# Attention head order through the value product, the packed context and the output projection weights

A Trainium2 kernel in raw Bass, reviewed for correctness before it was run.

## The reference

~~~python
import numpy as np
import jax
import jax.numpy as jnp
def _softmax(x, axis=-1):
    return jax.nn.softmax(x, axis=axis)
def _gelu(x):
    return jax.nn.gelu(x, approximate=True)
def _silu(x):
    return jax.nn.silu(x)
def _sigmoid(x):
    return jax.nn.sigmoid(x)
def _layernorm(x, axis=-1, eps=1e-05):
    m = jnp.mean(x, axis=axis, keepdims=True)
    v = jnp.var(x, axis=axis, keepdims=True)
    return (x - m) / jnp.sqrt(v + eps)
def _scatter_add(tgt, idx, src, axis=0):
    return tgt.at[idx].add(src)
def _segment_sum(src, seg, n):
    return jax.ops.segment_sum(src, seg, n)
kernel_name = 'mk_decoder_postln_d1_seqx_r4_8337d4'
def setup_inputs(seed: int=0):
    np.random.seed(seed)
    _w = jnp.asarray
    def _rec_inputs():
        import jax
        import jax.numpy as jnp
        _rk = jax.random.key(seed)
        x = 7.22e-05 + 1 * jax.random.normal(jax.random.fold_in(_rk, 1), (16, 256, 256), jnp.float32)
        _lenS = 256 - jax.random.randint(jax.random.fold_in(_rk, 7), (16,), 0, max(1, 256 // 4) + 1, jnp.int32)
        _lenS2 = 256 - jax.random.randint(jax.random.fold_in(_rk, 8), (16,), 0, max(1, 256 // 4) + 1, jnp.int32)
        _ctx_1024P = jax.random.normal(jax.random.fold_in(_rk, 11), (16, 16, 256), jnp.float32)
        _ctx_1024c = jax.random.dirichlet(jax.random.fold_in(_rk, 511), 0.3 * jnp.ones((16,), jnp.float32), (16, 256))
        _ctx_1024t = jnp.einsum('bsk,bkd->bsd', _ctx_1024c, _ctx_1024P)
        _ctx_1024t = _ctx_1024t * jax.lax.rsqrt(jnp.mean(jnp.square(_ctx_1024t)) + 1e-12) * 0.953939
        ctx_1024 = 4.13588e-05 + 0.999923 * (_ctx_1024t + 0.3 * jax.random.normal(jax.random.fold_in(_rk, 611), (16, 256, 256), jnp.float32))
        return (x, ctx_1024)
    x, ctx_1024 = _rec_inputs()
    def _L0_attn_setup():
        import jax, jax.numpy as jnp
        import numpy as np
        EMB = 256
        HEADS = 16
        HEADSIZE = EMB // HEADS
        EPS = 1e-05
        def _layernorm(x, g, b):
            m = jnp.mean(x, axis=-1, keepdims=True)
            v = jnp.mean((x - m) ** 2, axis=-1, keepdims=True)
            return (x - m) * jax.lax.rsqrt(v + EPS) * g + b
        key = jax.random.key(seed)
        ks = jax.random.split(key, 6)
        B, T = (4, 512)
        s = 1.0 / np.sqrt(EMB)
        return {'x': jax.random.normal(ks[0], (B, T, EMB), dtype=jnp.float32), 'Wk': jax.random.normal(ks[1], (EMB, EMB), dtype=jnp.float32) * s, 'Wq': jax.random.normal(ks[2], (EMB, EMB), dtype=jnp.float32) * s, 'Wv': jax.random.normal(ks[3], (EMB, EMB), dtype=jnp.float32) * s, 'Wo': jax.random.normal(ks[4], (EMB, EMB), dtype=jnp.float32) * s, 'bo': jnp.zeros((EMB,), dtype=jnp.float32), 'kln_g': jnp.ones((HEADSIZE,), dtype=jnp.float32), 'kln_b': jnp.zeros((HEADSIZE,), dtype=jnp.float32), 'qln_g': jnp.ones((HEADSIZE,), dtype=jnp.float32), 'qln_b': jnp.zeros((HEADSIZE,), dtype=jnp.float32)}
    _L0_attn_all = _L0_attn_setup()
    _L0_attn_in = {k: v for k, v in _L0_attn_all.items() if k in ('Wk', 'Wq', 'Wv', 'Wo', 'bo', 'kln_g', 'kln_b', 'qln_g', 'qln_b')}
    del _L0_attn_all
    def _L0_xattn_setup():
        import jax, jax.numpy as jnp
        import numpy as np
        D_MODEL = 256
        NUM_HEADS = 16
        HEAD_DIM = D_MODEL // NUM_HEADS
        ROPE_BASE = 10000.0
        def _rope_cos_sin(seq_len, head_dim, dtype):
            inv_freq = 1.0 / ROPE_BASE ** (jnp.arange(0, head_dim, 2, dtype=jnp.float32) / head_dim)
            t = jnp.arange(seq_len, dtype=jnp.float32)
            freqs = jnp.einsum('i,j->ij', t, inv_freq)
            emb = jnp.concatenate([freqs, freqs], axis=-1)
            return (jnp.cos(emb).astype(dtype), jnp.sin(emb).astype(dtype))
        def _rotate_half(x):
            x1, x2 = jnp.split(x, 2, axis=-1)
            return jnp.concatenate([-x2, x1], axis=-1)
        key = jax.random.key(seed)
        ks = jax.random.split(key, 12)
        B, S, D = (4, 512, D_MODEL)
        scale = 1.0 / np.sqrt(D)
        inp = {'query': jax.random.normal(ks[0], (B, S, D), jnp.float32), 'key': jax.random.normal(ks[1], (B, S, D), jnp.float32), 'value': jax.random.normal(ks[2], (B, S, D), jnp.float32), 'Wq': jax.random.normal(ks[3], (D, D), jnp.float32) * scale, 'bq': jnp.zeros((D,), jnp.float32), 'Wk': jax.random.normal(ks[4], (D, D), jnp.float32) * scale, 'bk': jnp.zeros((D,), jnp.float32), 'Wv': jax.random.normal(ks[5], (D, D), jnp.float32) * scale, 'bv': jnp.zeros((D,), jnp.float32), 'Wo': jax.random.normal(ks[6], (D, D), jnp.float32) * scale, 'bo': jnp.zeros((D,), jnp.float32)}
        return inp
    _L0_xattn_all = _L0_xattn_setup()
    _L0_xattn_in = {k: v for k, v in _L0_xattn_all.items() if k in ('Wq', 'bq', 'Wk', 'bk', 'Wv', 'bv', 'Wo', 'bo')}
    del _L0_xattn_all
    def _L0_ffn_setup():
        import jax, jax.numpy as jnp
        import numpy as np
        S, B, H, F, E, K = (512, 2, 256, 512, 8, 2)
        def _moe_forward(hidden_states, router_w, w1, b1, w2, b2):
            s, b, h = hidden_states.shape
            T = s * b
            x = hidden_states.reshape(T, h)
            logits = jnp.einsum('th,eh->te', x, router_w)
            topk_logits, topk_idx = jax.lax.top_k(logits, K)
            probs = jax.nn.softmax(topk_logits, axis=-1)
            combine = jnp.zeros((T, E), dtype=x.dtype)
            combine = combine.at[jnp.arange(T)[:, None], topk_idx].add(probs.astype(x.dtype))
            hmid = jnp.einsum('th,efh->etf', x, w1) + b1[:, None, :]
            hmid = jax.nn.gelu(hmid, approximate=False)
            y = jnp.einsum('etf,ehf->eth', hmid, w2) + b2[:, None, :]
            out = jnp.einsum('eth,te->th', y, combine)
            return out.reshape(s, b, h)
        key = jax.random.key(seed)
        ks = jax.random.split(key, 6)
        std = 0.02
        return {'hidden_states': jax.random.normal(ks[0], (S, B, H), dtype=jnp.float32), 'router_w': jax.random.normal(ks[1], (E, H), dtype=jnp.float32) * std, 'w1': jax.random.normal(ks[2], (E, F, H), dtype=jnp.float32) * (1.0 / np.sqrt(H)), 'b1': jnp.zeros((E, F), dtype=jnp.float32), 'w2': jax.random.normal(ks[3], (E, H, F), dtype=jnp.float32) * (1.0 / np.sqrt(F)), 'b2': jnp.zeros((E, H), dtype=jnp.float32)}
    _L0_ffn_all = _L0_ffn_setup()
    _L0_ffn_in = {k: v for k, v in _L0_ffn_all.items() if k in ('router_w', 'w1', 'b1', 'w2', 'b2')}
    del _L0_ffn_all
    return {'x': x, 'ctx_1024': ctx_1024, 'L0_attn_Wk': _L0_attn_in['Wk'], 'L0_attn_Wq': _L0_attn_in['Wq'], 'L0_attn_Wv': _L0_attn_in['Wv'], 'L0_attn_Wo': _L0_attn_in['Wo'], 'L0_attn_bo': _L0_attn_in['bo'], 'L0_attn_kln_g': _L0_attn_in['kln_g'], 'L0_attn_kln_b': _L0_attn_in['kln_b'], 'L0_attn_qln_g': _L0_attn_in['qln_g'], 'L0_attn_qln_b': _L0_attn_in['qln_b'], 'L0_xattn_Wq': _L0_xattn_in['Wq'], 'L0_xattn_bq': _L0_xattn_in['bq'], 'L0_xattn_Wk': _L0_xattn_in['Wk'], 'L0_xattn_bk': _L0_xattn_in['bk'], 'L0_xattn_Wv': _L0_xattn_in['Wv'], 'L0_xattn_bv': _L0_xattn_in['bv'], 'L0_xattn_Wo': _L0_xattn_in['Wo'], 'L0_xattn_bo': _L0_xattn_in['bo'], 'L0_ffn_router_w': _L0_ffn_in['router_w'], 'L0_ffn_w1': _L0_ffn_in['w1'], 'L0_ffn_b1': _L0_ffn_in['b1'], 'L0_ffn_w2': _L0_ffn_in['w2'], 'L0_ffn_b2': _L0_ffn_in['b2']}
def reference(x, ctx_1024, L0_attn_Wk, L0_attn_Wq, L0_attn_Wv, L0_attn_Wo, L0_attn_bo, L0_attn_kln_g, L0_attn_kln_b, L0_attn_qln_g, L0_attn_qln_b, L0_xattn_Wq, L0_xattn_bq, L0_xattn_Wk, L0_xattn_bk, L0_xattn_Wv, L0_xattn_bv, L0_xattn_Wo, L0_xattn_bo, L0_ffn_router_w, L0_ffn_w1, L0_ffn_b1, L0_ffn_w2, L0_ffn_b2):
    import jax
    import jax.numpy as jnp
    def _L0_attn_ref(x, Wk, Wq, Wv, Wo, bo, kln_g, kln_b, qln_g, qln_b):
        import jax, jax.numpy as jnp
        import numpy as np
        EMB = 256
        HEADS = 16
        HEADSIZE = EMB // HEADS
        EPS = 1e-05
        def _layernorm(x, g, b):
            m = jnp.mean(x, axis=-1, keepdims=True)
            v = jnp.mean((x - m) ** 2, axis=-1, keepdims=True)
            return (x - m) * jax.lax.rsqrt(v + EPS) * g + b
        B, T, E = x.shape
        k = jnp.einsum('bte,fe->btf', x, Wk).reshape(B, T, HEADS, HEADSIZE)
        q = jnp.einsum('bte,fe->btf', x, Wq).reshape(B, T, HEADS, HEADSIZE)
        v = jnp.einsum('bte,fe->btf', x, Wv).reshape(B, T, HEADS, HEADSIZE)
        k = _layernorm(k, kln_g, kln_b)
        q = _layernorm(q, qln_g, qln_b)
        scale = E ** (-0.25)
        q = q * scale
        k = k * scale
        dot = jnp.einsum('bihd,bjhd->bhij', q, k)
        causal = jnp.triu(jnp.ones((T, T), dtype=bool), k=1)
        dot = jnp.where(causal, -jnp.inf, dot)
        att = jax.nn.softmax(dot, axis=-1)
        out = jnp.einsum('bhij,bjhd->bihd', att, v).reshape(B, T, E)
        return jnp.einsum('bte,fe->btf', out, Wo) + bo
    def _L0_xattn_ref(query, key, value, Wq, bq, Wk, bk, Wv, bv, Wo, bo):
        import jax, jax.numpy as jnp
        import numpy as np
        D_MODEL = 256
        NUM_HEADS = 16
        HEAD_DIM = D_MODEL // NUM_HEADS
        ROPE_BASE = 10000.0
        def _rope_cos_sin(seq_len, head_dim, dtype):
            inv_freq = 1.0 / ROPE_BASE ** (jnp.arange(0, head_dim, 2, dtype=jnp.float32) / head_dim)
            t = jnp.arange(seq_len, dtype=jnp.float32)
            freqs = jnp.einsum('i,j->ij', t, inv_freq)
            emb = jnp.concatenate([freqs, freqs], axis=-1)
            return (jnp.cos(emb).astype(dtype), jnp.sin(emb).astype(dtype))
        def _rotate_half(x):
            x1, x2 = jnp.split(x, 2, axis=-1)
            return jnp.concatenate([-x2, x1], axis=-1)
        B, T, D = query.shape
        H, hd = (NUM_HEADS, HEAD_DIM)
        Q = (query @ Wq + bq).reshape(B, T, H, hd).transpose(0, 2, 1, 3)
        K = (key @ Wk + bk).reshape(B, -1, H, hd).transpose(0, 2, 1, 3)
        V = (value @ Wv + bv).reshape(B, -1, H, hd).transpose(0, 2, 1, 3)
        cos, sin = _rope_cos_sin(T, hd, Q.dtype)
        Q = Q * cos + _rotate_half(Q) * sin
        K = K * cos + _rotate_half(K) * sin
        scores = jnp.einsum('bhtd,bhsd->bhts', Q, K) / jnp.sqrt(jnp.asarray(hd, Q.dtype))
        attn = jax.nn.softmax(scores, axis=-1)
        context = jnp.einsum('bhts,bhsd->bhtd', attn, V)
        context = context.transpose(0, 2, 1, 3).reshape(B, T, D)
        return context @ Wo + bo
    def _L0_ffn_ref(hidden_states, router_w, w1, b1, w2, b2):
        import jax, jax.numpy as jnp
        import numpy as np
        S, B, H, F, E, K = (512, 2, 256, 512, 8, 2)
        def _moe_forward(hidden_states, router_w, w1, b1, w2, b2):
            s, b, h = hidden_states.shape
            T = s * b
            x = hidden_states.reshape(T, h)
            logits = jnp.einsum('th,eh->te', x, router_w)
            topk_logits, topk_idx = jax.lax.top_k(logits, K)
            probs = jax.nn.softmax(topk_logits, axis=-1)
            combine = jnp.zeros((T, E), dtype=x.dtype)
            combine = combine.at[jnp.arange(T)[:, None], topk_idx].add(probs.astype(x.dtype))
            hmid = jnp.einsum('th,efh->etf', x, w1) + b1[:, None, :]
            hmid = jax.nn.gelu(hmid, approximate=False)
            y = jnp.einsum('etf,ehf->eth', hmid, w2) + b2[:, None, :]
            out = jnp.einsum('eth,te->th', y, combine)
            return out.reshape(s, b, h)
        return _moe_forward(hidden_states, router_w, w1, b1, w2, b2)
    x = _layernorm(x + _L0_attn_ref(x, L0_attn_Wk, L0_attn_Wq, L0_attn_Wv, L0_attn_Wo, L0_attn_bo, L0_attn_kln_g, L0_attn_kln_b, L0_attn_qln_g, L0_attn_qln_b), axis=-1)
    x = _layernorm(x + _L0_xattn_ref(x, ctx_1024, ctx_1024, L0_xattn_Wq, L0_xattn_bq, L0_xattn_Wk, L0_xattn_bk, L0_xattn_Wv, L0_xattn_bv, L0_xattn_Wo, L0_xattn_bo), axis=-1)
    x = _layernorm(x + _L0_ffn_ref(x, L0_ffn_router_w, L0_ffn_w1, L0_ffn_b1, L0_ffn_w2, L0_ffn_b2), axis=-1)
    return x
_drawn_inputs = setup_inputs
def setup_inputs(seed=0):
    import zlib
    import numpy as np
    out = dict(_drawn_inputs(seed))
    spreads = {'L0_attn_bo': (0.0, 0.1),
     'L0_attn_kln_g': (1.0, 0.2),
     'L0_attn_kln_b': (0.0, 0.8),
     'L0_attn_qln_g': (1.0, 0.2),
     'L0_attn_qln_b': (0.0, 0.316),
     'L0_xattn_bq': (0.0, 0.1),
     'L0_xattn_bk': (0.0, 0.1),
     'L0_xattn_bv': (0.0, 0.1),
     'L0_xattn_bo': (0.0, 0.1),
     'L0_ffn_b1': (0.0, 0.1),
     'L0_ffn_b2': (0.0, 0.1)}
    factors = {}
    for name, (base, spread) in spreads.items():
        noise = np.random.default_rng([zlib.crc32(name.encode()), seed]).standard_normal(out[name].shape)
        drawn = base * np.exp(spread * noise) if base else spread * noise
        out[name] = jnp.asarray(drawn.astype(out[name].dtype))
    for name, factor in factors.items():
        out[name] = (out[name] * factor).astype(out[name].dtype)
    return out
~~~

## The kernel before

This version passed the check below.

Parts that the change does not touch are left out, as marked.

~~~python
from contextlib import ExitStack
from itertools import count as counting
import numpy as np
import concourse.bass as bass
from concourse import mybir
F32 = mybir.dt.float32
BF16 = mybir.dt.bfloat16
I32 = mybir.dt.int32
ALU = mybir.AluOpType
ACT = mybir.ActivationFunctionType
AX = mybir.AxisListType
P = 128
B, T, E, H = 16, 256, 256, 16
D = E // H
NT = T // P
KC = E // P
N = B * T
NE, F, TOPK = 8, 512, 2
FC = F // P
EPS = 1e-5
GRP = 4
NG = H // GRP
PADDED = 32
STRIPS = P // PADDED
MASKED = -1e30
LOWEST = -3e38
MAGIC = 0x5F3759DF - 2 ** 31
REGION = N + P
PADS = NE * REGION
ROW = 272
COL_CW, COL_ID = E, E + NE
TILES = (TOPK * N - P) // P + NE
ROW_BUFFERS, OUT_BUFFERS, W1_BUFFERS = 5, 3, 4
NORM_GROUPS = (8, 8, 8, 4, 4)
CHUNKS = 11
BLOCKS = 2 * B
QK_AT, V_AT, SQUARE_AT, VAR_AT, CHAIN_AT, SCALE_AT = 0, 2, 2, 3, 4, 6
TURN_Q01, TURN_K01, TURN_Q23, TURN_K23 = 6, 7, 9, 9
SUM_AT, LAY_AT = 3, 6
SCORE_AT, MAXT_AT, EXP_AT, WEIGH_AT = 8, 12, 13, 14
PACK_AT, PROJECT_AT, LN_AT = 16, 19, 21
TURN_X2, LOGITS_AT, FIRST_AT, SECOND_AT, RANK_AT, PLACE_AT = 22, 23, 25, 26, 27, 29
QUARTERS = 4 * (BLOCKS - 1) + PLACE_AT + 1
BATCHES = {B + 1: 2, B + 3: 2, B + 5: 2, B + 7: 2, B + 9: 2, B + 11: 2, B + 13: 2, B + 14: 1, B + 15: 1}
ROUTED = NT * max(BATCHES.values())
def block_at(q, at):
    n, rest = divmod(q - at, 4)
    return n if rest == 0 and 0 <= n < BLOCKS else None
def group_at(q, at):
    u = q - at
    return divmod(u, NG) if 0 <= u < NG * BLOCKS else None
def crossed(n):
    return n >= B
# ... lines 54 to 86 left out
RING = ring_places()
def decoder_block(nc, x, xT, ctxT, wqk_self, wv_self, wo_self, wq_x, wk_x, wv_x, wo_x, bo_self, bo_x,
                  gains, shifts, bq_x, bk_x, bv_x, rope, router, w1, b1, w2, b2, consts, tables, out):
    p_dram = nc.dram_tensor("p_dram", (TOPK * N + 2 * NE * P, E), F32, kind="Internal").ap()
    xs_dram = nc.dram_tensor("xs_dram", (PADS + NE * P, ROW), F32, kind="Internal").ap()
    with ExitStack() as ctx:
        def sb(name, shape, dt=F32):
            return ctx.enter_context(nc.sbuf_tensor(name, shape, dt))
        def sem(name):
            return ctx.enter_context(nc.semaphore(name))
# ... lines 97 to 124 left out
        w1s = big[:, 0:W1_BUFFERS * KC * F].rearrange("p (a c f) -> p a c f", a=W1_BUFFERS, c=KC)
        pT = sb("pT", [P, 2, GRP, NT * T])
        vaug = sb("vaug", [P, 4, NT, H, PADDED])
        oT = sb("oT", [P, 2, NG, T])
        qkn = sb("qkn", [P, 2, NT, 2 * E])
# ... lines 130 to 135 left out
        y = sb("y", [P, NT, E])
        part = sb("part", [P, 2, 3, GRP, NG])
        nmaxT = sb("nmaxT", [H, T])
        bst = sb("bst", [P, NT, 6])
# ... lines 140 to 152 left out
        posf = sb("posf", [P, ROUTED * TOPK])
        posi = sb("posi", [P, len(BATCHES), ROUTED * TOPK], I32)
        prob = sb("prob", [P, ROUTED, TOPK])
        odds = sb("odds", [P, 3, ROUTED])
        tokid = sb("tokid", [P, N // P])
        zrow = sb("zrow", [P, ROW])
        cnt = sb("cnt", [P, 8, NE])
        cnti = sb("cnti", [P, 2, NE], I32)
        tbl = sb("tbl", [P, 2, TILES])
        tbli = sb("tbli", [P, 2, TILES], I32)
        aside = sb("aside", [P, TILES])
        surplus = sb("surplus", [P, TILES])
        jrows = sb("jrows", [P, TILES])
        rowid = sb("rowid", [P, OUT_BUFFERS, 1], I32)
        stats = sb("stats", [P, 8, 6])
        moments = sb("moments", [P, 8, 2])
        ls = sb("ls", [P, 2, 5, 8])
        b1T = sb("b1T", [P, NE, FC])
        pflat = pT[:].rearrange("p u h t -> p (u h t)")
        b2s = w_self[:].rearrange("p (e f) -> p e f", e=NE)
        oflat = oT[:].rearrange("p u g t -> p (u g t)")
        rows = oflat[:, 0:ROW_BUFFERS * ROW].rearrange("p (a e) -> p a e", a=ROW_BUFFERS)
        xsT = oflat[:, 1408:1408 + 2 * E].rearrange("p (a e) -> p a e", a=2)
        ye = pflat[:, NE * E:NE * E + OUT_BUFFERS * E].rearrange("p (a e) -> p a e", a=OUT_BUFFERS)
        hpre = qkn[:, 0]
        hact = qkn[:, 1]
        def halves(group):
            n = NORM_GROUPS[group]
            at = sum(NORM_GROUPS[:group])
            flat = big[:] if at < 16 else w2s[:].rearrange("p c e f -> p (c e f)")
            k0 = (at % 16) * TOPK * E
            assert at % 16 + n <= 16
            return flat[:, k0:k0 + TOPK * n * E].rearrange("p (k n e) -> p k n e", k=TOPK, n=n)
        cst = pflat[:, 0:3 * P].rearrange("p (a t) -> p a t", a=3)
        bqk = pflat[:, 512:512 + 2 * E].rearrange("p (q e) -> p q e", q=2)
        bv = pflat[:, 1024:1024 + E]
        bvT = pflat[:, 1280:1280 + E].rearrange("p (c t) -> p c t", c=KC)
        gb = pflat[:, 1536:1536 + 2 * NT * 2 * D].rearrange("p (a t q d) -> p a t q d", a=2, t=NT, q=2)
        gp = pflat[:, 1792:1792 + 4 * P].rearrange("p (j i d) -> p j i d", j=4, i=GRP)
        turned_bias = pflat[:, 2304:2304 + 2 * E].rearrange("p (q e) -> p q e", q=2)
        wm = pflat[:, 2816:2816 + 64]
        columns4 = pflat[:, 3072:3072 + 4 * P].rearrange("p (j t) -> p j t", j=STRIPS)
        PS = ctx.enter_context(nc.psum_tensor("PS", [P, 4096], F32))
        def bank(k):
            return PS[:, k * 512:(k + 1) * 512]
        S_BANK, ST_BANK = (2, 3, 0, 1), (2, 3, 4, 5)
        S_HALF, ST_HALF = (PS[:, 1024:2048], PS[:, 0:1024]), (PS[:, 1024:2048], PS[:, 2048:3072])
        passed = sem("passed")
        early_in, late_in = sem("early_in"), sem("late_in")
        ident_ready, centered = sem("ident_ready"), sem("centered")
        mask_laid, mask_pe, mask_ready = sem("mask_laid"), sem("mask_pe"), sem("mask_ready")
        init_link, pool_ready, zrow_ready = sem("init_link"), sem("pool_ready"), sem("zrow_ready")
        gp_ready, gp_pe, gv_ready = sem("gp_ready"), sem("gp_pe"), sem("gv_ready")
        bvT_pe, bvT_ready = sem("bvT_pe"), sem("bvT_ready")
        vbias_pe, bo_ready, bias_link = sem("vbias_pe"), sem("bo_ready"), sem("bias_link")
        xin_in, xb_in = sems("xin_in", 2), sems("xb_in", 2)
        ring_filled = [sem("ring_filled_0"), sem("ring_filled_1")]
        ring_drained = [sem("ring_drained_0"), sem("ring_drained_1")]
        squared, head_var = sem("squared"), sem("head_var")
        chain_link, scaled = sem("chain_link"), sem("scaled")
        rope_link, summed, roped = sem("rope_link"), sem("summed"), sem("roped")
        scores_pe, max_a, max_b = sem("scores_pe"), sem("max_a"), sem("max_b")
        combined, max_in = sem("combined"), sem("max_in")
        scoresT_pe, exp_a, exp_b = sem("scoresT_pe"), sem("exp_a"), sem("exp_b")
        masked = sem("masked")
        packed_in = sems("packed_in", 2)
        inverted, divided = sem("inverted"), sem("divided")
        xb_ready, y_link = sem("xb_ready"), sem("y_link")
        shift_ready, row_ready = sem("shift_ready"), sem("row_ready")
        router_link, gap_ready, odds_ready = sem("router_link"), sem("gap_ready"), sem("odds_ready")
        hot_ready, cw_ready, rank_ready = sem("hot_ready"), sem("cw_ready"), sem("rank_ready")
        place_ready = sem("place_ready")
        scattered = sem("scattered")
        moe_in, biases_in = sem("moe_in"), sem("biases_in")
        table_link, table_ready = sem("table_link"), sem("table_ready")
        pads_out = sem("pads_out")
        rows_in = sems("rows_in", ROW_BUFFERS)
        w1_in = sems("w1_in", W1_BUFFERS)
        xsT_pe, xsT_ready, h_pe, hpre_ready = sem("xsT_pe"), sem("xsT_ready"), sem("h_pe"), sem("hpre_ready")
        hact_ready, y_pe = sem("hact_ready"), sem("y_pe")
        biased, rowid_ready = sem("biased"), sem("rowid_ready")
        stored = sems("stored", OUT_BUFFERS)
        halves_in, added = sems("halves_in", len(NORM_GROUPS)), sem("added")
        norm_link, norm_ready, normed, out_done = sem("norm_link"), sem("norm_ready"), sem("normed"), sem("out_done")
        N_EARLY, N_LATE, N_POOL = 2, 16, 4
        PADS_DONE = 16 * (PADS // (CHUNKS * P) + 1)
        iota8 = small[:, 0:8]
        iota8_region = small[:, 8:16]
        pcol = small[:, 16:17]
        idcol = small[:, 17:18]
        jrow = small[:, 32:32 + TILES]
        tri8 = small[:, 128:192].rearrange("p (e f) -> p e f", e=NE)
        assert 32 + TILES <= 128
        def bc(ap, n):
            return ap.unsqueeze(len(ap.shape)).to_broadcast(list(ap.shape) + [n])
        def ring_slot(job):
            return bank(6 + RING[job] % 2)
        def filled_by(job):
            return ring_filled[RING[job] % 2]
        def drained_by(job):
            return ring_drained[RING[job] % 2]
        def await_room(pe, job):
            if RING[job] >= 2:
                pe.wait_ge(drained_by(job), RING[job] // 2)
        def await_filled(eng, job):
            eng.wait_ge(filled_by(job), RING[job] // 2 + 1)
        def await_drained(eng, job):
            eng.wait_ge(drained_by(job), RING[job] // 2 + 1)
        def tile_rows(n, t):
            return rows_all[:, (n % B) * NT + t, 0:E]
        def batch_tiles(last):
            k = BATCHES[last]
            return NT * k, (last - k + 1 - B) * NT
        def batch_of(n):
            return min(last for last in BATCHES if last >= n)
        def batch_index(last):
            return sorted(BATCHES).index(last)
        def stored_in(o):
            return len(range(o, TILES, OUT_BUFFERS))
        def expert_of(eng, j):
            return eng.value_load(tbli[0:1, 0, j:j + 1], min_val=0, max_val=NE - 1)
        def stored_before(j):
            return 16 * (j // OUT_BUFFERS)
        block = ctx.enter_context(nc.Block())
        @block.sync
        def _(sp):
            def load_xin(n):
                if n is None:
                    return
                if n >= 2:
                    await_filled(sp, ("v", n - 2))
                src = (ctxT if crossed(n) else xT).rearrange("(c p) n -> p c n", p=P)
                s = n % B
                sp.dma_start(xin[:, n % 2], src[:, :, s * T:(s + 1) * T]).then_inc(xin_in[n % 2], 16)
            def load_xb(n):
                if n is None or crossed(n):
                    return
                if n >= 2:
                    await_drained(sp, ("wo", n - 2))
                src = x.rearrange("(n p) e -> p n e", p=P)
                sp.dma_start(xb[:, n % 2], src[:, n * NT:(n + 1) * NT, :]).then_inc(xb_in[n % 2], 16)
            def lay_max(n):
                if n is None:
                    return
                await_drained(sp, ("maxT", n))
                for i in range(GRP):
                    sp.dma_start(qkT[PADDED * i + D:PADDED * i + D + 1, n % 3, 0],
                                 nmaxT[GRP * i:GRP * i + GRP, :]).then_inc(max_in, 16)
            def pack(n, b):
                if n is None:
                    return
                if b == 0 and n >= 1:
                    await_filled(sp, ("wo", n - 1))
                for g in range(2 * b, 2 * b + 2):
                    await_drained(sp, ("pv", (n, g)))
                for k in range(2):
                    for i in range(GRP):
                        r0, r1 = PADDED * i + D * k, PADDED * i + D * b
                        sp.dma_start(packed[r1:r1 + D, k], oT[r0:r0 + D, n % 2, 2 * b:2 * b + 2, :]
                                     ).then_inc(packed_in[n % 2], 16)
            def lay_pads(n):
                first = 2 * (n - 2)
                for k in range(first, first + 2):
                    if not 0 <= k < PADS // (CHUNKS * P):
                        continue
                    dst = xs_dram[k * CHUNKS * P:(k + 1) * CHUNKS * P, :].rearrange("(a p) w -> p a w", p=P)
                    sp.dma_start(dst, zrow[:].unsqueeze(1).to_broadcast([P, CHUNKS, ROW])).then_inc(pads_out, 16)
                if n == 2:
                    dst = xs_dram[PADS:PADS + NE * P, :].rearrange("(a p) w -> p a w", p=P)
                    sp.dma_start(dst, zrow[:].unsqueeze(1).to_broadcast([P, NE, ROW])).then_inc(pads_out, 16)
            sp.dma_start(cst, consts).then_inc(early_in, 16)
            sp.dma_start(w_qk, wqk_self).then_inc(early_in, 16)
            load_xin(0)
            for dst, src in ((small[:], tables), (w_v, wv_self), (gb[:, 0], gains), (gb[:, 1], shifts),
                             (w_o, wo_self), (wx_q[:], wq_x), (wx_k[:], wk_x), (wx_v[:], wv_x),
                             (wx_o[:], wo_x), (bo[:, 0], bo_self), (bo[:, 1], bo_x), (bqk[:, 0], bq_x),
                             (bqk[:, 1], bk_x), (bv, bv_x), (cs[:], rope), (rw[:], router)):
                sp.dma_start(dst, src).then_inc(late_in, 16)
            load_xin(1)
            for q in range(QUARTERS):
                lay_max(block_at(q, MAXT_AT))
                n = block_at(q, V_AT - 7)
                if n is not None and n >= 2:
                    load_xin(n)
                load_xb(block_at(q, MAXT_AT + 1))
                pack(block_at(q, PACK_AT), 0)
                pack(block_at(q, PACK_AT + 1), 1)
                n = block_at(q, MAXT_AT)
                if n is not None:
                    lay_pads(n)
                if n == B + 3:
# ... lines 344 to 378 left out
                    sp.dma_start(halves(group)[:, k], src[k].rearrange("(p n) e -> p n e", p=P)
                                 ).then_inc(halves_in[group], 16)
            for group, n in enumerate(NORM_GROUPS):
                r0 = P * sum(NORM_GROUPS[:group])
                sp.wait_ge(normed, group + 1)
                sp.dma_start(out[r0:r0 + n * P, :].rearrange("(p n) e -> p n e", p=P), halves(group)[:, 1]
                             ).then_inc(out_done, 16)
            sp.wait_ge(out_done, 16 * len(NORM_GROUPS))
        @block.tensor
        def _(pe):
            def score(u):
                if u is None:
                    return
                n, g = u
                k = NG * n + g
                if g == 0:
                    await_drained(pe, ("q01", n))
                    await_drained(pe, ("k01", n))
                elif g == 2:
                    await_drained(pe, ("q23", n))
                    await_drained(pe, ("k23", n))
                if k >= 1:
                    pe.wait_ge(max_b, k)
                    pe.wait_ge(max_a, k)
                before = k + SCORE_AT - EXP_AT - 1
                if before >= 0:
                    pe.wait_ge(exp_a, before + 1)
                a = qkT[:, n % 3]
                cross = crossed(n)
                if not cross:
                    if k == 0:
                        pe.wait_ge(mask_ready, 1)
                    for j in range(STRIPS):
                        for i in range(GRP):
                            r0, r1 = PADDED * i, PADDED * (i + 1)
                            diagonal = bank(S_BANK[i])[:, 0:2 * T].rearrange("p (t k) -> p t k", t=2)
                            pe.matmul(diagonal[:, :, PADDED * j:PADDED * (j + 1)], strips[r0:r1, j, :],
                                      identb[r0:r1, r0:r1].unsqueeze(1).to_broadcast([PADDED, NT, PADDED]),
                                      start=(j == 0), stop=False, skip_group_check=True)
                for t in range(NT):
                    for i in range(GRP):
                        r0 = PADDED * i
                        q = a[r0:r0 + D, 0, g, t * P:(t + 1) * P]
                        if cross:
                            o = bank(S_BANK[i])[:, t * T:(t + 1) * T]
                            ins = pe.matmul(o, q, a[r0:r0 + D, 1, g, :], start=True, stop=True)
                        elif t == 0:
                            o = bank(S_BANK[i])[:, 0:P]
                            ins = pe.matmul(o, q, a[r0:r0 + D, 1, g, 0:P], start=False, stop=True,
                                            skip_group_check=True)
                        else:
                            o = bank(S_BANK[i])[:, P:P + T]
                            ins = pe.matmul(o, q, a[r0:r0 + D, 1, g, :], start=False, stop=True,
                                            skip_group_check=True)
                ins.then_inc(scores_pe, 1)
            def score_T(u, q):
                if u is None:
                    return
                n, g = u
                k = NG * n + g
                if g == 0:
                    pe.wait_ge(max_in, 64 * (n + 1))
                other = group_at(q, SCORE_AT)
                if other is not None:
                    pe.wait_ge(max_a, NG * other[0] + other[1] + 1)
                if k >= 1:
                    pe.wait_ge(exp_a, k)
                    pe.wait_ge(exp_b, k)
                a = qkT[:, n % 3]
                for kt in range(NT):
                    for i in range(GRP):
                        r0, r1 = PADDED * i, PADDED * i + D + 1
                        keys = a[r0:r1, 1, g, kt * P:(kt + 1) * P]
                        q0 = 0 if crossed(n) else kt * P
                        o = bank(ST_BANK[i])[:, kt * T:kt * T + T - q0]
                        ins = pe.matmul(o, keys, a[r0:r1, 0, g, q0:T], start=True, stop=True)
                ins.then_inc(scoresT_pe, 1)
            def weigh(u):
                if u is None:
                    return
                n, g = u
                k = NG * n + g
                job = ("pv", u)
                if g == 0:
                    await_drained(pe, ("v", n))
                if crossed(n):
                    pe.wait_ge(exp_a, k + 1)
                    pe.wait_ge(exp_b, k + 1)
                else:
                    pe.wait_ge(masked, 2 * (k + 1))
                await_room(pe, job)
                o = ring_slot(job)
                for kt in range(NT):
                    for i in range(GRP):
                        q0 = 0 if crossed(n) else kt * P
                        ins = pe.matmul(o[PADDED * i:PADDED * (i + 1), q0:T], vaug[:, n % 4, kt, GRP * g + i, :],
                                        pT[:, k % 2, i, kt * T:kt * T + T - q0],
                                        start=(kt == 0), stop=(kt == NT - 1), skip_group_check=True)
                ins.then_inc(filled_by(job), 1)
            def turn_max(n):
                if n is None:
                    return
                job = ("maxT", n)
                pe.wait_ge(max_b, NG * (n + 1))
                pe.wait_ge(max_a, NG * (n + 1))
                if not crossed(n):
                    pe.wait_ge(combined, n + 1)
                await_room(pe, job)
                for t in range(NT):
                    ins = pe.transpose(ring_slot(job)[0:H, t * P:(t + 1) * P],
                                       part[:, n % 2, t].rearrange("p i g -> p (i g)"), ident[:])
                ins.then_inc(filled_by(job), 1)
            def turn_rows(job, n, s):
                pe.wait_ge(row_ready, s + 1)
                await_room(pe, job)
                for t in range(NT):
                    for c in range(KC):
                        o = (c * NT + t) * P
                        ins = pe.transpose(ring_slot(job)[:, o:o + P], tile_rows(n, t)[:, c * P:(c + 1) * P],
                                           ident[:])
                ins.then_inc(filled_by(job), 1)
            def turn_x1(n):
                if n is not None and crossed(n):
                    turn_rows(("x1T", n), n, n - B)
            def turn_x2(n):
                if n is not None and crossed(n):
                    turn_rows(("x2T", n), n, n)
            def project_qk(n, t):
                if n is None:
                    return
                job = (("qk0", "qk1")[t], n)
                if t == 0:
                    pe.wait_ge(xin_in[n % 2], 16 * (n // 2 + 1))
                    if n == 0:
                        pe.wait_ge(centered, 1)
                    if n == B:
                        pe.wait_ge(late_in, 16 * N_LATE)
                    if crossed(n):
                        await_drained(pe, ("x1T", n))
                await_room(pe, job)
                a, o = xin[:, n % 2], ring_slot(job)
                if crossed(n):
                    for w, a1, e0 in ((wx_q, x1T[:], 0), (wx_k, a, E)):
                        for c in range(KC):
                            ins = pe.matmul(o[:, e0:e0 + E], a1[:, c, t * P:(t + 1) * P], w[:, c, :],
                                            start=(c == 0), stop=(c == KC - 1))
                else:
                    for c in range(KC):
                        ins = pe.matmul(o, a[:, c, t * P:(t + 1) * P], w_qk[:, c, :],
                                        start=(c == 0), stop=(c == KC - 1))
                ins.then_inc(filled_by(job), 1)
            def project_v(n):
                if n is None:
                    return
                job = ("v", n)
                if n == 0:
                    pe.wait_ge(late_in, 16 * N_LATE)
                await_room(pe, job)
                w = wx_v if crossed(n) else w_v
                for t in range(NT):
                    for c in range(KC):
                        ins = pe.matmul(ring_slot(job)[:, t * E:(t + 1) * E], xin[:, n % 2, c, t * P:(t + 1) * P],
                                        w[:, c, :], start=(c == 0), stop=(c == KC - 1))
                ins.then_inc(filled_by(job), 1)
            def turn_qk(name, n, qk, half):
                if n is None:
                    return
                job = (name, n)
                if crossed(n):
                    pe.wait_ge(roped, n - B + 1)
                else:
                    pe.wait_ge(scaled, n + 1)
                await_room(pe, job)
                for j in range(2):
                    for t in range(NT):
                        g = 2 * half + j
                        src = pad[:, t, qk, GRP * g:GRP * (g + 1), :].rearrange("p h d -> p (h d)")
                        ins = pe.transpose(ring_slot(job)[:, j * T + t * P:j * T + (t + 1) * P], src, ident[:])
                ins.then_inc(filled_by(job), 1)
            def project_o(n):
                if n is None:
                    return
                job = ("wo", n)
                pe.wait_ge(divided, n + 1)
                await_room(pe, job)
                w = wx_o if crossed(n) else w_o
                for t in range(NT):
                    for c in range(KC):
                        ins = pe.matmul(ring_slot(job)[:, t * E:(t + 1) * E], packed[:, 0, c, t * P:(t + 1) * P],
                                        w[:, c, :], start=(c == 0), stop=(c == KC - 1))
                ins.then_inc(filled_by(job), 1)
# ... lines 570 to 686 left out
        def _(act):
# ... lines 688 to 713 left out
            def weights(u, half):
# ... lines 715 to 718 left out
                if half == 0:
# ... lines 720 to 723 left out
                    if k >= 2:
                        await_filled(act, ("pv", divmod(k - 2, NG)))
                wide = 2 * T if crossed(n) else P + T
                src = ST_HALF[half].rearrange("p (i c) -> p i c", i=2)[:, :, 0:wide]
# ... lines 728 to 747 left out
            def drain_v(n):
# ... lines 749 to 754 left out
                if n >= 4:
                    await_filled(act, ("pv", (n - 4, NG - 1)))
                act.activation(vaug[:, n % 4, :, :, 0:D],
                               ring_slot(job).rearrange("p (t h d) -> p t h d", t=NT, d=D), ACT.Copy
                               ).then_inc(drained_by(job), 1)
# ... lines 760 to 846 left out
        def _(dve):
            dve.wait_ge(early_in, 16 * N_EARLY)
            dve.tensor_copy(ident[:], cst[:, 0, :]).then_inc(ident_ready, 1)
            n_init = counting(1)
            for i in range(GRP):
                ins = dve.tensor_copy(columns4[:, :, PADDED * i:PADDED * (i + 1)],
                                      cst[:, 1, :].rearrange("p (j m) -> p j m", j=STRIPS))
            ins.then_inc(mask_laid, 1)
# ... lines 855 to 870 left out
            for a in range(2):
                src = gb[:, a, 0].unsqueeze(2).to_broadcast([P, 2, GRP, D])
                dve.tensor_scalar(gp[:, 2 * a:2 * a + 2, :, 0:D], src, float(E) ** -0.25, None, ALU.mult
                                  ).then_inc(init_link, 1)
# ... lines 875 to 1281 left out
        def _(pool):
# ... lines 1283 to 1285 left out
            pool.memset(pad[:, :, 1, :, D:D + 1], 1.0).then_inc(pool_ready, 1)
            pool.memset(vaug[:], 1.0).then_inc(pool_ready, 1)
            pool.wait_ge(late_in, 16 * N_LATE)
            def prepare_rope():
# ... lines 1290 to 1294 left out
                    def table(j, lo, hi):
                        return cs[:, j, t, :, lo:hi].unsqueeze(2).to_broadcast([P, 2, H, hi - lo])
                    pool.tensor_tensor(r4, b4, table(0, 0, D), ALU.mult)
                    pool.tensor_tensor(s4[:, :, :, 0:h], b4[:, :, :, h:D], table(1, 0, h), ALU.mult)
                    pool.tensor_tensor(s4[:, :, :, h:D], b4[:, :, :, 0:h], table(1, h, D), ALU.mult
                                       ).then_inc(bias_link, 1)
                    pool.wait_ge(bias_link, next(n_bias))
                    ins = pool.tensor_tensor(rb[:, t], rb[:, t], turned_bias.rearrange("p q e -> p (q e)"), ALU.add)
                    ins.then_inc(bias_link, 1)
                    pool.wait_ge(bias_link, next(n_bias))
                pool.sem_inc(pool_ready, 1)
            prepare_rope()
            def add_bias(n):
                if n is None:
                    return
                if crossed(n):
                    s = n - B
                    pool.wait_ge(row_ready, s + 1)
                    await_drained(pool, ("wo", n - 2))
                    src = rows_all[:, s * NT:(s + 1) * NT, 0:E]
                    if n == B:
                        pool.wait_ge(bo_ready, 1)
                else:
                    pool.wait_ge(xb_in[n % 2], 16 * (n // 2 + 1))
                    src = xb[:, n % 2]
                pool.tensor_tensor(xb[:, n % 2], src, bo[:, int(crossed(n))].unsqueeze(1).to_broadcast([P, NT, E]),
                                   ALU.add).then_inc(xb_ready, 1)
            def mask(u, half):
                if u is None or crossed(u[0]):
                    return
                k = NG * u[0] + u[1]
                pool.wait_ge((exp_a, exp_b)[half], k + 1)
                d = pT[:, k % 2, 2 * half:2 * half + 2, 0:P + T].rearrange("p i (b q) -> p i b q", b=3)[:, :, 0:3:2]
                pool.affine_select(d, d, [[0, 2], [0, 2], [1, P]], ALU.is_ge, 0.0, base=0, channel_multiplier=-1
                                   ).then_inc(masked, 1)
            def scatter(q):
                for last in BATCHES:
                    nt, t0 = batch_tiles(last)
                    j = q - (4 * last + PLACE_AT)
                    if not 0 <= 2 * j < nt * TOPK and not (q == QUARTERS - 1 and 0 <= j):
                        continue
                    if j == 0:
                        pool.wait_ge(place_ready, batch_index(last) + 1)
                        pool.wait_ge(cw_ready, batch_index(last) + 1)
                    if j == 0 and batch_index(last) == 0:
                        pool.wait_ge(pads_out, PADS_DONE)
                    ends = nt * TOPK if q == QUARTERS - 1 else min(2 * j + 2, nt * TOPK)
                    for c in range(2 * j, ends):
                        apart(pool)
                        pool.indirect_dma_start(
                            out=xs_dram,
                            out_offset=bass.IndirectOffsetOnAxis(ap=posi[:, batch_index(last), c:c + 1], axis=0),
                            in_=rows_all[:, t0 + c // TOPK, :], in_offset=None
                            ).then_inc(scattered, 16)
            for q in range(QUARTERS):
                r = q % 4
                if r == 0:
                    add_bias(block_at(q, MAXT_AT + 4))
                mask(group_at(q, EXP_AT), 0)
                mask(group_at(q, EXP_AT), 1)
                scatter(q)
                if q == 12:
                    pool.dma_start(w2s[:], w2).then_inc(moe_in, 16)
            for j in range(TILES):
                o = j % OUT_BUFFERS
                pool.wait_ge(rowid_ready, j + 1)
                apart(pool)
                pool.indirect_dma_start(
                    out=p_dram, out_offset=bass.IndirectOffsetOnAxis(ap=rowid[:, o, 0:1], axis=0),
                    in_=ye[:, o], in_offset=None).then_inc(stored[o], 16)
def shape_constants():
    ident = np.eye(P, dtype=np.float32)
    later = np.triu(np.ones((P, P), np.float32), 1)
    cst = np.stack([ident, later * np.float32(MASKED), later], axis=1)
    small = np.zeros((P, 256), np.float32)
    small[:, 0:8] = np.arange(NE)
    small[:, 8:16] = np.arange(NE) * REGION
    small[:, 16] = np.arange(P)
    small[:, 17] = np.arange(P) + N
    small[:, 32:32 + TILES] = np.arange(TILES)
    small[:, 128:192] = np.tril(np.ones((NE, NE), np.float32)).reshape(-1)
    inv = (1.0 / np.float32(10000.0) ** (np.arange(0, D, 2, dtype=np.float32) / np.float32(D))).astype(np.float32)
    ang = np.arange(T, dtype=np.float32)[:, None] * inv
    ang = np.concatenate([ang, ang], 1)
    sign = np.concatenate([-np.ones(D // 2), np.ones(D // 2)]).astype(np.float32)
    rope = np.stack([np.cos(ang), np.sin(ang) * sign]).astype(np.float32)
    rope = rope.reshape(2, NT, P, 1, D).transpose(2, 0, 1, 3, 4)
    rope = np.concatenate([rope * np.float32(D ** -0.5), rope], axis=3)
    return cst, small, np.ascontiguousarray(rope)
def kernel(**inputs):
    import concourse.bacc as bacc
    from concourse.bass_utils import run_bass_kernel_spmd
    a = {k: np.asarray(v) for k, v in inputs.items()}
    def rows_of(w):
        return w.reshape(-1, P, w.shape[1]).transpose(1, 0, 2)
    c, i, b, d = np.meshgrid(range(KC), range(GRP), range(2), range(D), indexing="ij")
    by_row = ((GRP * (2 * b + c) + i) * D + d).reshape(-1)
    def spread(v):
        return np.broadcast_to(v, (P,) + v.shape)
    def qk(q, k):
        return np.broadcast_to(np.stack([q, k]), (P, NT, 2, D))
    cst, small, rope = shape_constants()
    arrays = {
        "x": a["x"].reshape(N, E),
        "xT": a["x"].reshape(N, E).T,
        "ctxT": a["ctx_1024"].reshape(N, E).T,
        "wqk_self": rows_of(np.concatenate([a["L0_attn_Wq"].T, a["L0_attn_Wk"].T], axis=1)),
        "wv_self": rows_of(a["L0_attn_Wv"].T),
        "wo_self": rows_of(a["L0_attn_Wo"].T[by_row]),
        "wq_x": rows_of(a["L0_xattn_Wq"]),
        "wk_x": rows_of(a["L0_xattn_Wk"]),
        "wv_x": rows_of(a["L0_xattn_Wv"]),
        "wo_x": rows_of(a["L0_xattn_Wo"][by_row]),
        "bo_self": spread(a["L0_attn_bo"]),
        "bo_x": spread(a["L0_xattn_bo"]),
        "gains": qk(a["L0_attn_qln_g"], a["L0_attn_kln_g"]),
        "shifts": qk(a["L0_attn_qln_b"], a["L0_attn_kln_b"]),
        "bq_x": spread(a["L0_xattn_bq"]),
        "bk_x": spread(a["L0_xattn_bk"]),
        "bv_x": spread(a["L0_xattn_bv"][by_row]),
        "rope": rope,
        "router": rows_of(a["L0_ffn_router_w"].T),
        "w1": a["L0_ffn_w1"].reshape(NE, F, KC, P).transpose(3, 2, 0, 1),
        "b1": spread(a["L0_ffn_b1"]),
        "w2": a["L0_ffn_w2"].reshape(NE, E, FC, P).transpose(3, 2, 0, 1),
        "b2": spread(a["L0_ffn_b2"]),
        "consts": cst,
        "tables": small,
    }
    arrays = {k: np.ascontiguousarray(v) for k, v in arrays.items()}
    nc = bacc.Bacc("TRN2", target_bir_lowering=False, num_devices=1)
    args = [nc.dram_tensor(k, v.shape, mybir.dt.from_np(v.dtype), kind="ExternalInput").ap()
            for k, v in arrays.items()]
    args.append(nc.dram_tensor("result", (N, E), F32, kind="ExternalOutput").ap())
    decoder_block(nc, *args)
    r = run_bass_kernel_spmd(nc, [arrays], core_ids=[0])
    return r.results[0]["result"].reshape(B, T, E)
~~~

## The change

The packed context has rows in the order chunk, strip, pair, dimension, which used to require the host to permute the rows of both output projections and the cross-attention value bias with `by_row`. The change picks the value head for each group and strip through a small function `head(g, i)`, so that packed rows come out in natural head order. The host permutation then disappears, and `Wo` and `bv` are loaded as they are. Instruction counts, semaphores and buffers stay the same.

~~~diff
--- before.py
+++ after.py
@@ -244,8 +244,11 @@
         tri8 = small[:, 128:192].rearrange("p (e f) -> p e f", e=NE)
         assert 32 + TILES <= 128
         def bc(ap, n):
             return ap.unsqueeze(len(ap.shape)).to_broadcast(list(ap.shape) + [n])
+        def head(g, i):
+            b, c = divmod(g, 2)
+            return 8 * c + 2 * i + b
         def ring_slot(job):
             return bank(6 + RING[job] % 2)
         def filled_by(job):
             return ring_filled[RING[job] % 2]
@@ -470,9 +473,9 @@
                 o = ring_slot(job)
                 for kt in range(NT):
                     for i in range(GRP):
                         q0 = 0 if crossed(n) else kt * P
-                        ins = pe.matmul(o[PADDED * i:PADDED * (i + 1), q0:T], vaug[:, n % 4, kt, GRP * g + i, :],
+                        ins = pe.matmul(o[PADDED * i:PADDED * (i + 1), q0:T], vaug[:, n % 4, kt, head(g, i), :],
                                         pT[:, k % 2, i, kt * T:kt * T + T - q0],
                                         start=(kt == 0), stop=(kt == NT - 1), skip_group_check=True)
                 ins.then_inc(filled_by(job), 1)
             def turn_max(n):
@@ -1386,10 +1389,8 @@
     from concourse.bass_utils import run_bass_kernel_spmd
     a = {k: np.asarray(v) for k, v in inputs.items()}
     def rows_of(w):
         return w.reshape(-1, P, w.shape[1]).transpose(1, 0, 2)
-    c, i, b, d = np.meshgrid(range(KC), range(GRP), range(2), range(D), indexing="ij")
-    by_row = ((GRP * (2 * b + c) + i) * D + d).reshape(-1)
     def spread(v):
         return np.broadcast_to(v, (P,) + v.shape)
     def qk(q, k):
         return np.broadcast_to(np.stack([q, k]), (P, NT, 2, D))
@@ -1399,20 +1400,20 @@
         "xT": a["x"].reshape(N, E).T,
         "ctxT": a["ctx_1024"].reshape(N, E).T,
         "wqk_self": rows_of(np.concatenate([a["L0_attn_Wq"].T, a["L0_attn_Wk"].T], axis=1)),
         "wv_self": rows_of(a["L0_attn_Wv"].T),
-        "wo_self": rows_of(a["L0_attn_Wo"].T[by_row]),
+        "wo_self": rows_of(a["L0_attn_Wo"].T),
         "wq_x": rows_of(a["L0_xattn_Wq"]),
         "wk_x": rows_of(a["L0_xattn_Wk"]),
         "wv_x": rows_of(a["L0_xattn_Wv"]),
-        "wo_x": rows_of(a["L0_xattn_Wo"][by_row]),
+        "wo_x": rows_of(a["L0_xattn_Wo"]),
         "bo_self": spread(a["L0_attn_bo"]),
         "bo_x": spread(a["L0_xattn_bo"]),
         "gains": qk(a["L0_attn_qln_g"], a["L0_attn_kln_g"]),
         "shifts": qk(a["L0_attn_qln_b"], a["L0_attn_kln_b"]),
         "bq_x": spread(a["L0_xattn_bq"]),
         "bk_x": spread(a["L0_xattn_bk"]),
-        "bv_x": spread(a["L0_xattn_bv"][by_row]),
+        "bv_x": spread(a["L0_xattn_bv"]),
         "rope": rope,
         "router": rows_of(a["L0_ffn_router_w"].T),
         "w1": a["L0_ffn_w1"].reshape(NE, F, KC, P).transpose(3, 2, 0, 1),
         "b1": spread(a["L0_ffn_b1"]),
~~~

## The check

The check is the build for the chip, then a run in the instruction-level simulator with its race detector on. The run must end, and the outputs must be finite and agree with the reference within bounds. The ways it can end:

A. it passes
B. a data race: two accesses to the same memory (SBUF, PSUM or DRAM) that nothing orders, a PSUM bank conflict among them
C. a semaphore race: a wait that different increments can meet, or an increment or clear that is not ordered with a wait and can change what the wait sees
D. deadlock or hang: instructions wait on each other for ever, whether the build finds the cycle, the simulator stops, or the run times out
E. NaN or inf turns up in an output or on the way
F. wrong values: finite, but they differ from the reference by more than the check allows
G. a read of memory that was never written or still holds another tile's data, or an access out of bounds
H. the build refuses the kernel: no space, an operand or instruction that the hardware rules do not allow, or a check of the builder such as low-precision accumulation
I. the chip stops the program with an error

## The review, before the run

The diff touches one operand index in `weigh`, adds the pure function `head`, and removes `by_row` from three host arrays. Nothing else moves.

**Synchronisation: unchanged.** `weigh` still waits on `await_drained(pe, ("v", n))`. That job's single ACTIVATE writes all 16 heads of `vaug[:, n % 4, :, :, 0:D]`, so any head index is covered. Reuse of the slot is guarded by `await_filled(act, ("pv", (n - 4, NG - 1)))`, which comes after all four groups. Waits on `exp_a`, `exp_b` and `masked`, ring room and increments keep their counts.

**Bounds and initialisation: safe.** `8 * c + 2 * i + b` runs from 0 to 8+6+1=15 and is a bijection over (g, i). The ones columns are set by `pool.memset(vaug[:], 1.0)` for every head. Operand shapes, start partitions and PSUM destinations are as before.

**Packed rows against `Wo`: consistent.** `pack` copies strip i, group g=2b+c to rows `PADDED * i + D * b` of chunk c. The row in natural order is 128c+32i+16b+d, which is (8c+2i+b)·16+d. That is dimension d of `head(g, i)`, so unpermuted `wo_self` and `wo_x` fit the value head placed there. `bv_x` loses the same permutation as `wo_x`, so their folded product stays right.

**Scores against values: this does not close.** The other matmul operand is `pT[:, k % 2, i, ...]`, the exponentials for group g, strip i. Their scores come from `qkT[..., g, ...]` at strip i, filled by `turn_qk` from `src = pad[:, t, qk, GRP * g:GRP * (g + 1), :]`. Strip i of group g is therefore slot 4g+i of `pad`.

The previous version multiplied that `pT` by `vaug[..., GRP * g + i, :]`. `drain_v` stores V in natural head order from unpermuted `Wv`. Since that version passed, slot 4g+i holds head 4g+i.

The change leaves `turn_qk`, `wqk_self`, `wq_x`, `wk_x` and the q/k biases in that order. The diff has no other hunk that could reorder Q and K.

The attention weights of head 4g+i now multiply the values of head 8c+2i+b:
- g=0, i=1: weights of head 1, values of head 2.
- g=1, i=0: weights of head 4, values of head 8.
- g=2, i=0: weights of head 8, values of head 1.

Agreement needs 8b+4c+i = 8c+2i+b, or 7b = 4c+i. Only (b,c,i) = (0,0,0) and (1,1,3) satisfy it, so heads 0 and 15 are right and 14 of 16 are wrong, in both attention layers. The Trainium skill, "TensorE: Matmul & The Clock Gate", defines a matmul as the transposed stationary operand times the moving one. The engine has no notion of heads, so nothing reports the mismatch.

**Size of the error.** Denominators come from the same `pT` through the ones columns, so each row is still a proper average and stays finite. Self-attention logits are mild, with a spread of very roughly 0.3. Exchanging weights still moves a head's output by about 0.04 at 128 keys, and by more for short causal rows. Only the first token of a sequence escapes in that layer.

Cross-attention logits have spread near 1 over a correlated context, so the shift there is likely 0.1 or more against a unit-scale residual. Changed rows can also flip the top-2 router choice. This is far above fp32 rounding.

**Least trust:** the `vaug[:, n % 4, kt, head(g, i), :]` operand beside an unchanged `pT`. A matching repair would draw heads `8c+b, +2, +4, +6` in `turn_qk`, or permute the Q/K weight columns and biases on the host.

Chances: A 2%, B 0.5%, C 0.3%, D 0.3%, E 0.4%, F 95.5%, G 0.4%, H 0.5%, I 0.1%.

Forecast: F

## The result

The version gave wrong values.

~~~text
output 0 (16, 256, 256): relative error 2.685e-01 (under 2e-2 is asked for); farthest at (0, 70, 35): -1.6532326936721802 for 0.8315126299858093
~~~

## The repair

A later version passed the same check. Against the failing version:

~~~diff
--- before.py
+++ after.py
@@ -239,21 +239,18 @@
         iota8 = small[:, 0:8]
         iota8_region = small[:, 8:16]
         pcol = small[:, 16:17]
         idcol = small[:, 17:18]
         jrow = small[:, 32:32 + TILES]
         tri8 = small[:, 128:192].rearrange("p (e f) -> p e f", e=NE)
         assert 32 + TILES <= 128
         def bc(ap, n):
             return ap.unsqueeze(len(ap.shape)).to_broadcast(list(ap.shape) + [n])
-        def head(g, i):
-            b, c = divmod(g, 2)
-            return 8 * c + 2 * i + b
         def ring_slot(job):
             return bank(6 + RING[job] % 2)
         def filled_by(job):
             return ring_filled[RING[job] % 2]
         def drained_by(job):
             return ring_drained[RING[job] % 2]
         def await_room(pe, job):
             if RING[job] >= 2:
                 pe.wait_ge(drained_by(job), RING[job] // 2)
@@ -300,24 +297,24 @@
                 await_drained(sp, ("maxT", n))
                 for i in range(GRP):
                     sp.dma_start(qkT[PADDED * i + D:PADDED * i + D + 1, n % 3, 0],
                                  nmaxT[GRP * i:GRP * i + GRP, :]).then_inc(max_in, 16)
             def pack(n, b):
                 if n is None:
                     return
                 if b == 0 and n >= 1:
                     await_filled(sp, ("wo", n - 1))
-                for g in range(2 * b, 2 * b + 2):
+                for g in range(b, NG, 2):
                     await_drained(sp, ("pv", (n, g)))
                 for k in range(2):
                     for i in range(GRP):
-                        r0, r1 = PADDED * i + D * k, PADDED * i + D * b
-                        sp.dma_start(packed[r1:r1 + D, k], oT[r0:r0 + D, n % 2, 2 * b:2 * b + 2, :]
+                        r0, r1 = PADDED * i + D * k, (GRP * b + i) * D
+                        sp.dma_start(packed[r1:r1 + D, k], oT[r0:r0 + D, n % 2, b::2, :]
                                      ).then_inc(packed_in[n % 2], 16)
             def lay_pads(n):
                 first = 2 * (n - 2)
                 for k in range(first, first + 2):
                     if not 0 <= k < PADS // (CHUNKS * P):
                         continue
                     dst = xs_dram[k * CHUNKS * P:(k + 1) * CHUNKS * P, :].rearrange("(a p) w -> p a w", p=P)
                     sp.dma_start(dst, zrow[:].unsqueeze(1).to_broadcast([P, CHUNKS, ROW])).then_inc(pads_out, 16)
                 if n == 2:
@@ -468,19 +465,19 @@
                     pe.wait_ge(exp_a, k + 1)
                     pe.wait_ge(exp_b, k + 1)
                 else:
                     pe.wait_ge(masked, 2 * (k + 1))
                 await_room(pe, job)
                 o = ring_slot(job)
                 for kt in range(NT):
                     for i in range(GRP):
                         q0 = 0 if crossed(n) else kt * P
-                        ins = pe.matmul(o[PADDED * i:PADDED * (i + 1), q0:T], vaug[:, n % 4, kt, head(g, i), :],
+                        ins = pe.matmul(o[PADDED * i:PADDED * (i + 1), q0:T], vaug[:, n % 4, kt, GRP * g + i, :],
                                         pT[:, k % 2, i, kt * T:kt * T + T - q0],
                                         start=(kt == 0), stop=(kt == NT - 1), skip_group_check=True)
                 ins.then_inc(filled_by(job), 1)
             def turn_max(n):
                 if n is None:
                     return
                 job = ("maxT", n)
                 pe.wait_ge(max_b, NG * (n + 1))
                 pe.wait_ge(max_a, NG * (n + 1))
~~~

## Which parts matter

Each of these was run through the same check:

- only the part of the repair at lines 309 to 309 (from `for g in range(2 * b, 2 * b + 2):`) of the failing version: gave wrong values, as before
- only the part of the repair at lines 313 to 314 (from `r0, r1 = PADDED * i + D * k, PADDED * i + D * b`) of the failing version: failed with a data race ("RaceCondition: Single-core race (core 0) / READ(oT) without proper synchronization with prior op WRITE(oT) which is Activation instruction #37, but this READ is only synchronized with Activation instructions through #36. The current op is SDMA packets on HWDGE queue of SP (qSPDynamicHW) engines 0,1,2,3,4,5,6,7,8,9,10,11,12,13,14,15 (#33 on engine 0). / Prior Instruction I-14424 : ACT Activation wait:S[ring_filled_0]>=14 out=[dt.float32@oT_set+512:[[2048, 128], [1, 256]]] in=[dt.float32@PS_set+3072:[[4096, 128], [1, 256]], 0, 1, 0] func=ActivationFunction")
- only the part of the repair at lines 477 to 477 (from `ins = pe.matmul(o[PADDED * i:PADDED * (i + 1), q0:T], vaug[:, n % 4, k`) of the failing version: gave wrong values, as before
- the repair without its part at lines 248 to 250 (from `def head(g, i):`) of the failing version: passed the check
- the repair without its part at lines 309 to 309 (from `for g in range(2 * b, 2 * b + 2):`) of the failing version: failed with a data race ("RaceCondition: Single-core race (core 0) / READ(oT) without proper synchronization with prior op WRITE(oT) which is Activation instruction #37, but this READ is only synchronized with Activation instructions through #36. The current op is SDMA packets on HWDGE queue of SP (qSPDynamicHW) engines 0,1,2,3,4,5,6,7,8,9,10,11,12,13,14,15 (#33 on engine 0). / Prior Instruction I-14424 : ACT Activation wait:S[ring_filled_0]>=14 out=[dt.float32@oT_set+512:[[2048, 128], [1, 256]]] in=[dt.float32@PS_set+3072:[[4096, 128], [1, 256]], 0, 1, 0] func=ActivationFunction")
- the repair without its part at lines 313 to 314 (from `r0, r1 = PADDED * i + D * k, PADDED * i + D * b`) of the failing version: gave wrong values, as before

## Why

**The fault.** The change rewrote one operand in `weigh`: `vaug[:, n % 4, kt, head(g, i), :]`. The other operand, `pT[:, k % 2, i, kt * T:kt * T + T - q0]`, kept its order. Its exponentials come from scores over `qkT[..., g, ...]` at strip i, and `turn_qk` fills that strip from `pad[:, t, qk, GRP * g:GRP * (g + 1), :]`. Strip i of group g therefore carries the attention weights of head 4g+i.

With g = 2b+c, `head(g, i)` is 8c+2i+b, while 4g+i is 8b+4c+i. They agree only where 7b = 4c+i, which gives heads 0 and 15. In both attention layers the other 14 heads multiply one head's weights by another head's values.

The denominators come from the same `pT` through the ones columns of `vaug`, so every result is still a finite average. The check reports a relative error of 2.685e-01 where 2e-2 is asked for.

**What the change wanted.** The old `pack` put group 2b+c, strip i at row 128c+32i+16b of the packed context, and `by_row` gave `Wo` the same order. Dropping `by_row` requires each packed row to hold the head that natural order gives it. Relabelling V alone satisfies `Wo`, but breaks the match with Q and K.

**The repair.** It has three needed places. The repair without line 477 is not among the runs, so the need for that one rests on the code.

- Line 477 returns the operand to `GRP * g + i`, so weights and values belong to the same head again. Alone it still gave wrong values. The old `pack` then puts head 8b+4c+i on the rows where unpermuted `Wo` expects head 8c+2i+b.
- Lines 313 to 314 move the reordering into the copy: `oT[r0:r0 + D, n % 2, b::2, :]` to `(GRP * b + i) * D`. Chunk c now holds group b+2c at row 128c+64b+16i, which is 16·(8c+4b+i). That is head 4(b+2c)+i in natural order. Without this part the repair gave wrong values.
- Line 309, `for g in range(b, NG, 2):`, makes the waits name the groups that the new copy reads. Without it, b = 0 waits for groups 0 and 1 but reads groups 0 and 2. The race message names the write at `oT_set+512`. With T = 256 that is group 2 of slot 0, exactly the group not waited for. This is real ordering for the new read. Alone it gave wrong values, since it leaves the changed `vaug` operand as it was.

Deleting `head` (lines 248 to 250) is tidying: the repair passes with the unused function left in. The three host lines that dropped `by_row` stay as the change made them and pass, so they were not wrong in themselves.

**Not settled.** No numbers are shown for the part runs. Nothing divides the error among self-attention, cross-attention and flipped router choices, or says why (0, 70, 35) is farthest. Reordering Q and K to match `head` instead was not run.

## On a chip

The fault would do the same harm on a chip: the kernel would finish with finite, wrong output and no error. This rests on the kernel's code and on the Trainium skill's page "TensorE: Matmul & The Clock Gate", by which a matmul multiplies the two operands it is given; nothing in it can tell that they belong to different heads.

## The review in hindsight

The review was right. The deciding step was to hold the changed `vaug` operand against the unchanged one: "Strip i of group g is therefore slot 4g+i of `pad`". It then used the earlier passing version to conclude that slot 4g+i holds head 4g+i. Solving 7b = 4c+i turned the suspicion into a count of 14 wrong heads.

It also checked that `pack` and unpermuted `Wo` fit the new value order, which is why the change looks complete when only the output side is traced. The run of line 477 alone bears out that these two sides must move together: restoring the operand without changing `pack` stayed wrong.

The repairs it suggested, on the Q/K side, differ from the one that passed and were not run. Its error sizes were rough estimates, and the result shows the total and the farthest element, not the shares.

## What to carry to other kernels

When a change relabels heads or any contracted index, list every operand that carries the label and recompute the mapping for each; here the value and `Wo` sides agreed while the attention weights kept the old order. Solve for the indices where old and new mapping agree, which shows how many heads are mismatched; the output projection then mixes them into every output column. When a reordering moves into a copy, move its waits along with the slices it reads: the repaired `pack` without its new wait loop raced on group 2, which the old loop does not wait for at b = 0.
